# A change to a kernel

A Trainium2 kernel in raw Bass. Each change is traced through the code before it is run; then its result is given, and at the end why.

## The inputs

From the reference program:

~~~python
kernel_name = 'mk_lm_tower_d1_tok_ids768_r4_59d24d'
~~~

The reference program's inputs, by name, type and shape:

~~~text
x: int32 [8, 256]
L0_tok_color_W: float32 [4, 64]
L0_tok_shape_W: float32 [4, 64]
L0_tok_quantity_W: float32 [4, 64]
L0_tok_special_W: float32 [6, 192]
L0_attn_qkv_w: float32 [2304, 192]
L0_attn_proj_w: float32 [192, 768]
L0_attn_proj_b: float32 [192]
L0_attn_tab_kv: float32 [30, 64]
L0_attn_tab_kh: float32 [30, 64]
L0_attn_tab_vv: float32 [30, 64]
L0_attn_tab_vh: float32 [30, 64]
L0_ffn_in_weight: float32 [768, 192]
L0_ffn_in_bias: float32 [768]
L0_ffn_out_weight: float32 [768, 192]
~~~

## The kernel

This version passes the check below. Parts that the changes do not touch are left out, as marked.

~~~python
from contextlib import ExitStack
import math
import numpy as np
import concourse.bass as bass
from concourse import mybir
F32 = mybir.dt.float32
F32R = mybir.dt.float32r
I32 = mybir.dt.int32
ALU = mybir.AluOpType
ACT = mybir.ActivationFunctionType
AX = mybir.AxisListType
B, S, D = 8, 256, 192
H, DH = 12, 64
PAIRS = H // 2
HID = 768
DA, DB = 128, D - 128
TC = S // 128
SIDE = int((S - 1) ** 0.5)
ROWS = (S - 1) // SIDE
MAX_REL = 14
REL = ROWS + SIDE
AUG = DH + REL
NGRP = ROWS + SIDE
VOCAB = 70
EPS = 1e-5
SCALE = DH ** -0.5
RPT, CPT = 5, 5
R_TILES = [range(g, min(g + RPT, ROWS)) for g in range(0, ROWS, RPT)]
C_TILES = [range(g, g + CPT) for g in range(0, SIDE, CPT)]
RN, CN = PAIRS * SIDE, PAIRS * ROWS
NTOK = S * B
CHUNK = H * DH
def plan(with_tail, with_front):
    steps = [[] for _ in range(H)]
    def put(s, *tiles):
        steps[s] += tiles
    if with_tail:
        put(4, ("ra", 0), ("ra", 1), ("ra", 2))
        put(5, ("ra", 3))
        put(6, ("rc", 0))
        put(7, ("rc", 1))
        put(8, ("rc", 2))
        put(9, ("o", 0))
    if with_front:
        put(0, ("x", 0))
        put(1, ("k", 0), ("k", 1))
        put(2, ("k", 2), ("q", 0))
        put(3, ("q", 1), ("q", 2))
        put(5, ("a", 0), ("a", 1))
        put(6, ("a", 2), ("a", 3))
        put(7, ("b", 0), ("b", 1))
        put(8, ("b", 2))
        put(9, ("v", 0))
        put(10, ("v", 1))
        put(11, ("v", 2), ("v", 3))
    return steps
TILES = {"x": 1, "q": 3, "k": 3, "a": len(R_TILES), "b": len(C_TILES), "v": 4,
         "ra": len(R_TILES), "rc": len(C_TILES), "o": 1}
FRONT = ("x", "q", "k", "a", "b", "v")
MERGED = sum(TILES.values())
FRONT_DMAS = 6
G_BANKS = 4
ON_ACT = {"x", "q", "v"}
ON_DVE = {"x", "k", "a", "b", "v", "ra", "rc", "o"}
class Batch:
    def __init__(self, k, i=None):
        self.k, self.i = k, i
        self.par = k % 2
    def at(self, n, c=0):
        if self.i is None:
            return n * self.k + c
        return self.i * (2 * n) + (n * self.k + c)
    def half(self, n, c=0):
        if self.i is None:
            return n * (self.k // 2) + c
        return self.i * n + (n * (self.k // 2) + c)
    def after(self, d):
        return Batch(self.k + d, self.i)
    def exists(self, d):
        return self.i is not None or 0 <= self.k + d < B
TURN, WEIGH = 2, 3
def behind(b, s, lag, do):
    if lag <= s < H + lag:
        do(b, s - lag)
    elif s < lag and b.exists(-1):
        do(b.after(-1), H + s - lag)
def wait(eng, sem, value):
    if not isinstance(value, int) or value > 0:
        eng.wait_ge(sem, value)
def high_low(eng, low, whole, high):
    return eng.tensor_tensor(low, whole, high.bitcast(F32), ALU.subtract)
def build(nc, tok, etab, pe, qkw, proj_w, proj_b, key_rel, key_t0, val_rel, val_t0, key_hot, val_hot,
          ident_in, w1_in, b1_in, w2_in, out):
    with ExitStack() as ctx:
        def sb(name, shape, dt=F32):
            return ctx.enter_context(nc.sbuf_tensor(name, shape, dt))
        def sem(name):
            return ctx.enter_context(nc.semaphore(name))
        bank = [ctx.enter_context(nc.psum_tensor(f"bank{n}", [128, 512], F32)) for n in range(8)]
        score_bank, pt_bank, u_bank, g_bank = bank[0:2], bank[2], bank[3], bank[4:8]
# ... lines 101 to 104 left out
        wa_hi = sb("wa_hi", [DA, 3 * H * DH], F32R)
        wa_lo = sb("wa_lo", [DA, 3 * H * DH], F32R)
        wb_hi = sb("wb_hi", [2 * DB, 3 * H * DH], F32R)
        shared = sb("shared", [128, (NGRP + 1) * 128], F32R)
        val_sb, wb_lo = shared[0:2 * REL].bitcast(F32), shared[DB:128, 0:3 * H * DH]
        pw_sb = sb("pw_sb", [128, PAIRS, D])
        pb_sb = sb("pb_sb", [128, D])
        key_rel_sb = sb("key_rel_sb", [128, NGRP + 2, 64])
# ... lines 113 to 117 left out
        h_sb = sb("h_sb", [128, B * TC, D])
# ... lines 119 to 126 left out
        a_stage, b_stage = k_pair[0:64], k_pair[64:128]
        Q = [sb(f"Q{p}", [AUG, H, S]) for p in range(2)]
        K = [sb(f"K{p}", [128, H, S]) for p in range(2)]
# ... lines 130 to 136 left out
        P = [sb(f"P{p}", [128, TC, S]) for p in range(3)]
        PT_hi = [sb(f"PT_hi{p}", [128, TC, S], F32R) for p in range(2)]
        PT_lo = [sb(f"PT_lo{p}", [128, TC, S], F32R) for p in range(2)]
        OT = [sb(f"OT{p}", [128, PAIRS, S]) for p in range(2)]
        WT = [sb(f"WT{p}", [2 * REL, PAIRS, S]) for p in range(2)]
        etab_sb = OT[0][0:VOCAB].rearrange("p r s -> p (r s)")[:, 0:D]
        pe_sb = P[0][:].rearrange("p t s -> p (t s)")[:, 0:TC * D].rearrange("p (t d) -> p t d", t=TC)
        hot_sb = P[1][:].rearrange("p t s -> p (t s)")[:, 0:TC * REL].rearrange("p (t f) -> p t f", t=TC)
        raw = [t[:].rearrange("p h s -> p (h s)")[:, c:c + CHUNK]
               for t, chunks_in in ((K[1], 4), (OT[1], 2)) for c in range(0, chunks_in * CHUNK, CHUNK)]
        w1a_hi, w1b_hi = wa_hi[:, 0:HID], wa_hi[:, HID:2 * HID]
        w1a_lo, w1b_lo = wa_lo[:, 0:HID], wa_lo[:, HID:2 * HID]
        w2_sb = K[B % 2][:].rearrange("p h s -> p (h s)")[:, 0:HID // 128 * D].rearrange("p (m n) -> p m n", n=D)
        w1a_dram, w1b_dram, val_dram = (
            nc.dram_tensor(n, shape, F32, kind="Internal").ap() for n, shape in
            (("w1a_raw", (DA, HID)), ("w1b_raw", (2 * DB, HID)), ("val_raw", (2 * REL, (NGRP + 1) * 128))))
        gT = [t[:, :, :] for t in (q_pair, k_pair)]
        obuf = [OT[p][:, :, :].rearrange("p r s -> p (r s)")[:, 0:TC * D].rearrange("p (t d) -> p t d", t=TC)
                for p in range(2)]
        def load(name):
            return sem("ld_" + name)
        ld_tok, ld_emb, ld_rel, ld_hot, ld_hot_v, ld_proj, ld_b1 = map(
            load, ("tok", "emb", "rel", "hot", "hot_v", "proj", "b1"))
# ... lines 160 to 177 left out
        in_dram = sem("in_dram")
        ld_val = sem("ld_val")
        ld_w2 = sem("ld_w2")
        hot_placed = sem("hot_placed")
# ... lines 182 to 186 left out
        moved = {kind: sem("moved_" + kind) for kind in TILES}
# ... lines 188 to 199 left out
        pt_lo_ready = sem("pt_lo_ready")
        pv_done = sem("pv_done")
        ot_ready = sem("ot_ready")
        wt_ready = sem("wt_ready")
        fx_full = sem("fx_full")
        fx_hi = sem("fx_hi")
        fx_lo = sem("fx_lo")
        f1_full = sem("f1_full")
# ... lines 208 to 211 left out
        def in_order(b, steps, first, before):
            seq = list(before)
            out_steps = []
            for tl in steps:
                cur = []
                for kind, j in tl:
                    tb = b.after(1) if kind in FRONT else b.after(-1)
                    n = len(seq) - G_BANKS
                    cur.append((tb, kind, j, (first + n) % G_BANKS, seq[n]))
                    seq.append((tb, kind, j))
                out_steps.append(cur)
            return out_steps
        def tiles(b):
            first = FRONT_TILES if b.k == 0 else 2 * FRONT_TILES + (b.k - 1) * MERGED
            return in_order(b, plan(b.exists(-1), b.exists(1)), first, [(b, "v", j) for j in range(4)])
        FRONT_TILES = sum(TILES[k] for k in FRONT)
        first_front = in_order(Batch(-1), plan(False, True), 0, [None] * G_BANKS)
        tail = [(Batch(B - 2), kind, j) for step in plan(True, False) for kind, j in step]
        last_tail = in_order(Batch(B), plan(True, False),
                             2 * FRONT_TILES + (B - 2) * MERGED + len(tail), tail[-G_BANKS:])
        whole, upper, lower = slice(0, 128), slice(0, 64), slice(64, 128)
        chunks = []
        for part in (1, 0, 2):
# ... lines 235 to 240 left out
        def _(sp):
            sp.dma_start(tok_sb, tok.rearrange("b s -> (b s)").partition_broadcast(VOCAB)).then_inc(ld_tok, 16)
            sp.dma_start(etab_sb, etab).then_inc(ld_emb, 16)
            sp.dma_start(pe_sb, pe.rearrange("(t p) d -> p t d", p=128)).then_inc(ld_emb, 16)
            for n, (src, rows, *_) in enumerate(chunks):
                for dst in rows:
                    sp.dma_start(raw[n][dst], src).then_inc(raw_in[n], 16)
            sp.wait_ge(zeroed, 1)
            for e in range(2):
                r = slice(64 * e, 64 * e + 64)
                sp.dma_start(key_rel_sb[r, :, 32 * e:32 * e + 32], key_rel).then_inc(ld_rel, 16)
                sp.dma_start(key_t0_sb[r, :], key_t0).then_inc(ld_rel, 16)
            sp.dma_start(val_t0_sb[:], val_t0.rearrange("(o a) d -> o a d", o=1)).then_inc(ld_rel, 16)
            sp.dma_start(hot_sb, val_hot.rearrange("(t p) f -> p t f", p=128)).then_inc(ld_hot_v, 16)
            sp.dma_start(K[0][DH:AUG, :, :], key_hot.unsqueeze(1).to_broadcast([REL, H, S])).then_inc(ld_hot, 16)
            sp.dma_start(pb_sb[:], proj_b.partition_broadcast(128)).then_inc(ld_proj, 16)
            sp.dma_start(pw_sb[:], proj_w.rearrange("(r p) n -> p r n", p=128)).then_inc(ld_proj, 16)
            sp.dma_start(b1_sb[:], b1_in).then_inc(ld_b1, 16)
            for dst, src in ((val_dram, val_rel), (w1a_dram, w1_in[0:DA, :]),
                             (w1b_dram[0:DB, :], w1_in[DA:D, :]), (w1b_dram[DB:128, :], w1_in[DA:D, :])):
                sp.dma_start(dst, src).then_inc(in_dram, 16)
            sp.wait_ge(raw_lo, 4)
            sp.dma_start(K[1][DH:AUG, :, :], key_hot.unsqueeze(1).to_broadcast([REL, H, S])).then_inc(ld_hot, 16)
            def known(value):
                return value if isinstance(value, int) else sp.snap(value)
            def place_front(b):
                qk_used = known(b.at(H, -H))
                ready = [known(b.at(n, n)) for n in (TILES["q"], 1, TILES["a"], TILES["b"])]
                wait(sp, scores_ready, qk_used)
                for src, dst, staged, n, sent in ((k_pair, K, k_ready, ready[1], k_sent),
                                                  (q_pair, Q, moved["q"], ready[0], front_dma)):
                    sp.wait_ge(staged, n)
                    for e in range(2):
                        sp.dma_start(dst[b.par][0:DH, e::2, :], src[64 * e:64 * e + 64, :, :]).then_inc(sent, 16)
                for src, kind, r0, n, ev in ((a_stage, "a", DH, ROWS, ready[2]), (b_stage, "b", DH + ROWS, SIDE, ready[3])):
                    sp.wait_ge(moved[kind], ev)
                    for e in range(2):
                        sp.dma_start(Q[b.par][r0:r0 + n, e::2, :], src[32 * e:32 * e + n, :, :]).then_inc(front_dma, 16)
            place_front(Batch(0))
            sp.wait_ge(in_dram, 64)
            sp.dma_start(val_sb, val_dram).then_inc(ld_val, 16)
            for k in range(1, B):
                place_front(Batch(k))
            sp.wait_ge(scores_ready, H * (B - 1))
            sp.dma_start(w2_sb, w2_in.rearrange("(m p) n -> p m n", p=128)).then_inc(ld_w2, 16)
            sp.wait_ge(filled["v"], TILES["v"] * B)
            for src, dst in ((w1a_dram, w1a_lo), (w1b_dram, w1b_lo)):
                sp.dma_start(dst.bitcast(F32), src).then_inc(ffn_raw, 16)
            with sp.Fori(0, B // 2) as i:
                for p in range(2):
                    sent, at = known(i + 1), known(Batch(p, i).at(1))
                    sp.wait_ge(o_ready[p], sent)
                    sp.dma_start(out[bass.ds(at, 1), :, :].rearrange("b (t p) d -> p (b t) d", p=128),
                                 obuf[p]).then_inc(o_sent[p], 16)
            for p in range(2):
                sp.wait_ge(o_sent[p], 16 * (B // 2))
        @block.gpsimd
        def _(pool):
            pool.iota(iota_i[:], [[0, 1]], base=0, channel_multiplier=1).then_inc(iota_done, 1)
            pool.memset(key_rel_sb[:], 0.0).then_inc(zeroed, 1)
            for n, (_, _, hi, lo, rows) in enumerate(chunks):
                pool.wait_ge(raw_hi, n + 1)
                if n > 0:
                    pool.wait_ge(raw_lo, n)
                high_low(pool, lo, raw[n][rows], hi[rows]).then_inc(raw_lo, 1)
            pool.wait_ge(raw_lo, len(chunks))
            pool.wait_ge(ld_hot_v, 16)
            for p in range(2):
                for t in range(TC):
                    pool.tensor_copy(V_hi[p][:, t, :, DH:AUG],
                                     hot_sb[:, t, :].unsqueeze(1).to_broadcast([128, H, REL])).then_inc(hot_placed, 1)
            def add_bias(b):
                pool.wait_ge(hn_ready, b.at(1, 1))
                o = h_sb[:, bass.ds(b.at(TC), TC), :]
                pool.tensor_tensor(o, o, pb_sb[:].unsqueeze(1).to_broadcast([128, TC, D]),
                                   ALU.add).then_inc(bias_added, 1)
            def scale(b, h):
                pool.wait_ge(rden_ready, b.at(H, h + 1))
                pool.tensor_tensor(P[h % 3][:], P[h % 3][:], rden[:, h % 4, :].unsqueeze(2).to_broadcast([128, TC, S]),
                                   ALU.mult).then_inc(probs_scaled, 1)
            def batch(b):
                for h in range(H):
                    scale(b, h)
                    if h == 1 and b.exists(1):
                        add_bias(b.after(1))
            def split_w1(n, hi, lo):
                if n == 0:
                    pool.wait_ge(ffn_raw, 32)
                pool.tensor_copy(hi, lo.bitcast(F32)).then_inc(ffn_hi, 1)
                pool.wait_ge(ffn_hi, n + 1)
                high_low(pool, lo, lo.bitcast(F32), hi).then_inc(ffn_split, 1)
            pool.wait_ge(ld_proj, 32)
            add_bias(Batch(0))
            batch(Batch(0))
            with pool.Fori(0, (B - 2) // 2) as i:
                batch(Batch(1, i))
                batch(Batch(2, i))
            for h in range(H):
                scale(Batch(B - 1), h)
                if h == 5:
                    split_w1(0, w1a_hi, w1a_lo)
                if h == 7:
                    split_w1(1, w1b_hi, w1b_lo)
        def split_x(eng, on_act, b, G, hi_sem, hi_count):
            p = b.par
            if on_act:
                eng.activation(x_hi[:], G[:, :].rearrange("p (a s) -> p a s", a=2), ACT.Copy).then_inc(hi_sem, 1)
            else:
                eng.wait_ge(hi_sem, hi_count)
                high_low(eng, x_hi[0:DB, 1, :], G[0:DB, S:2 * S], x_hi[0:DB, 1, :])
        def evacuate(eng, on_act, b, kind, j, bk):
            G = g_bank[bk]
            p = b.par
            eng.wait_ge(filled[kind], b.at(TILES[kind], j + 1))
            def copy(dst, src, scale=1.0):
                if on_act:
                    return eng.activation(dst, src, ACT.Copy, scale=scale)
                if scale != 1.0:
                    return eng.tensor_scalar(dst, src, scale, None, ALU.mult)
                return eng.tensor_copy(dst, src)
            if kind == "x" and on_act:
                wait(eng, filled["v"], b.at(4))
            if j == 0 and kind in ("q", "k"):
                wait(eng, front_dma, b.at(16 * FRONT_DMAS))
            if j == 0 and kind == "a":
                eng.wait_ge(k_sent, b.at(32, 32))
            if j == 0 and kind == "v" and on_act:
                wait(eng, pv_done, b.at(H, -H))
            if kind == "ra" and j == 0:
                eng.wait_ge(ot_ready, b.at(H, H))
            if kind == "rc" and j == 0:
                eng.wait_ge(moved["ra"], b.at(TILES["ra"], TILES["ra"]))
            if kind in ("q", "k"):
                dst = {"q": q_pair, "k": k_pair}[kind]
                ins = copy(dst[:, 2 * j:2 * j + 2, :], G[:, :].rearrange("p (r s) -> p r s", r=2),
# ... lines 376 to 381 left out
            elif kind == "v":
# ... lines 383 to 389 left out
                if t == 0:
                    v0 = whole_v[0:1]
                    eng.tensor_tensor(v0, v0, val_t0s[0:1, :].unsqueeze(1).to_broadcast([1, 6, DH]),
                                      ALU.add).then_inc(v0_added, 1)
                eng.wait_ge(moved_hi["v"], b.at(TILES["v"], j + 1))
                ins = high_low(eng, V_lo[p][:, t, heads, :], whole_v, hi)
            elif kind == "o":
                o = h_sb[:, bass.ds(b.at(TC), TC), :]
                ins = eng.tensor_tensor(o, G[:, 0:TC * D].rearrange("p (t d) -> p t d", t=TC), o, ALU.add)
            elif kind in ("a", "ra"):
                g = R_TILES[j]
                n = len(g)
                dst, src = (a_stage, G[0:64]) if kind == "a" else (OT[p][:], G[:])
                dst_g = dst[:, :, 1 + SIDE * g[0]:1 + SIDE * (g[0] + n)]
                src_g = src[:, 0:n * RN].rearrange("p (q r) -> p r q", r=PAIRS)
                ins = copy(dst_g, src_g) if kind == "a" else eng.tensor_tensor(dst_g, src_g, dst_g, ALU.add)
                if j == len(R_TILES) - 1:
                    c0 = n * RN
                    if kind == "a":
                        copy(a_stage[:, :, 0], G[0:64, c0:c0 + PAIRS])
                        ins = copy(b_stage[:, :, 0], G[0:64, c0 + PAIRS:c0 + 2 * PAIRS])
                    else:
                        ins = eng.tensor_tensor(OT[p][:, :, 0], G[:, c0:c0 + PAIRS], OT[p][:, :, 0], ALU.add)
            elif kind in ("b", "rc"):
                g = C_TILES[j]
                dst, src = (b_stage, G[0:64]) if kind == "b" else (OT[p][:], G[:])
                dst_g = dst[:, :, 1:S].rearrange("p r (a c) -> p r c a", c=SIDE)[:, :, g[0]:g[0] + CPT, :]
                src_g = src[:, 0:CPT * CN].rearrange("p (c a r) -> p r c a", c=CPT, r=PAIRS)
                ins = copy(dst_g, src_g) if kind == "b" else eng.tensor_tensor(dst_g, src_g, dst_g, ALU.add)
            ins.then_inc(moved[kind], 1)
        @block.scalar
        def _(act):
            act.dma_start(ident[:], ident_in).then_inc(ld_emb, 16)
            def split(n):
                act.wait_ge(raw_in[n], 16 * len(chunks[n][1]))
                act.activation(chunks[n][2], raw[n], ACT.Copy).then_inc(raw_hi, 1)
            def std(r):
                act.wait_ge(mv_done, r + 1)
                act.activation(rstd[:, passes[r]], mv[:, passes[r], 1], ACT.Sqrt, bias=eps_sb[:, 0:1]).then_inc(std_done, 1)
# ... lines 429 to 443 left out
            def move_pt(b, h):
                act.wait_ge(pt_full, b.at(H, h + 1))
                wait(act, pv_done, b.at(H, h - 1))
                act.activation(PT_hi[h % 2][:], pt_bank[:, :].rearrange("p (k q) -> p k q", k=TC),
                               ACT.Copy).then_inc(pt_hi_ready, 1)
            def move_ot(b, h):
                act.wait_ge(pv_done, b.at(H, h + 1))
                act.activation(OT[b.par][DH * (h % 2):DH * (h % 2) + DH, h // 2, :],
                               u_bank[0:DH, 0:S], ACT.Copy).then_inc(ot_ready, 1)
            def side(tl):
                for tb, kind, j, bk, _ in tl:
                    if kind in ON_ACT:
                        evacuate(act, True, tb, kind, j, bk)
            def batch(b):
                for s, tl in enumerate(tiles(b)):
                    behind(b, s, TURN, move_pt)
                    exps(b, s)
                    behind(b, s, WEIGH, move_ot)
                    side(tl)
# ... lines 463 to 476 left out
            def high_x(b):
                act.wait_ge(fx_full, b.at(1, 1))
                wait(act, f1_full, b.at(3))
                split_x(act, True, b, bank[6], fx_hi, None)
            def gelu(b):
                wait(act, f2_full, b.at(1, -1))
                for m in range(HID // 128):
                    if m % 2 == 0:
                        act.wait_ge(f1_full, b.at(3, m // 2 + 1))
                    act.activation(gT[b.par][:, m, :], bank[3 * b.par + m // 2][:, (m % 2) * S:(m % 2) * S + S],
                                   ACT.Gelu, bias=b1_sb[:, m:m + 1]).then_inc(g_ready, 1)
            def block_ff(b):
                high_x(b)
                gelu(b)
# ... lines 491 to 501 left out
        def _(dve):
# ... lines 503 to 510 left out
            def moments(b):
                for t in range(TC):
                    ins = dve.bn_stats(stats[:, bass.ds(b.at(TC, t), 1), :].rearrange("p a d -> p (a d)"),
                                       h_sb[:, bass.ds(b.at(TC, t), 1), :].rearrange("p a d -> p (a d)"))
                ins.then_inc(stats_done, 1)
            def aggregate(r):
                dve.wait_ge(stats_done, (1, B, 2 * B - 1, 2 * B)[r])
                for t in range(passes[r].start, passes[r].stop):
                    ins = dve.bn_aggr(mv[:, t, :], stats[:, t, :])
                ins.then_inc(mv_done, 1)
            def invert_std(r):
                dve.wait_ge(std_done, r + 1)
                dve.reciprocal(rstd[:, passes[r]], rstd[:, passes[r]]).then_inc(rstd_done, 1)
                dve.wait_ge(rstd_done, r + 1)
            def normalise(b, turned, done):
                wait(dve, turned, b.at(1))
                for t in range(TC):
                    n = bass.ds(b.at(TC, t), 1)
                    ins = dve.tensor_scalar(hn[:, t, :], h_sb[:, n, :].rearrange("p a d -> p (a d)"),
                                            mv[:, n, 0], rstd[:, n], ALU.subtract, ALU.mult)
                ins.then_inc(done, 1)
# ... lines 532 to 550 left out
            def maxima(b, h):
                dve.wait_ge(scores_ready, b.at(H, h + 1))
                dve.tensor_reduce(negmax[:, h % 4, :], score_bank[h % 2][:, :].rearrange("p (t s) -> p t s", t=TC),
                                  AX.X, ALU.max, negate=True).then_inc(negmax_ready, 1)
            def invert_sums(b, h):
                dve.wait_ge(probs_ready, b.at(H, h + 1))
                dve.reciprocal(rden[:, h % 4, :], den[:, h % 4, :]).then_inc(rden_ready, 1)
            def low_pt(b, h):
                dve.wait_ge(pt_hi_ready, b.at(H, h + 1))
                high_low(dve, PT_lo[h % 2][:], pt_bank[:, :].rearrange("p (k q) -> p k q", k=TC),
                         PT_hi[h % 2][:]).then_inc(pt_lo_ready, 1)
            def move_wt(b, h):
                dve.wait_ge(pv_done, b.at(H, h + 1))
                dve.tensor_copy(WT[b.par][REL * (h % 2):REL * (h % 2) + REL, h // 2, :],
                                u_bank[DH:AUG, 0:S]).then_inc(wt_ready, 1)
            def side(tl):
                for tb, kind, j, bk, _ in tl:
                    if kind == "o":
                        dve.wait_ge(bias_added, tb.at(1, 1))
                    if kind in ON_DVE:
                        evacuate(dve, False, tb, kind, j, bk)
                    if kind == "o":
                        dve.wait_ge(moved["o"], tb.at(1, 1))
                        moments(tb)
                    if kind == "k" and j == PAIRS // 2 - 1:
                        dve.wait_ge(moved["k"], tb.at(TILES["k"], TILES["k"]))
                        dve.tensor_scalar(k_pair[:, :, 0], k_pair[:, :, 0], key_t0s[:, 0:1], None,
                                          ALU.add).then_inc(k_ready, 1)
            def batch(b):
                for s, tl in enumerate(tiles(b)):
                    maxima(b, s)
                    behind(b, s, 1, invert_sums)
                    if s == 0 and b.exists(1):
                        normalise(b.after(1), filled["x"], hn_ready)
                    behind(b, s, TURN, low_pt)
                    behind(b, s, WEIGH, move_wt)
                    side(tl)
# ... lines 588 to 600 left out
            def results(b):
                p = b.par
                dve.wait_ge(f2_full, b.at(1, 1))
                wait(dve, o_sent[p], b.half(16))
                dve.tensor_tensor(obuf[p], bank[7][:, 0:TC * D].rearrange("p (t d) -> p t d", t=TC),
                                  h_sb[:, bass.ds(b.at(TC), TC), :], ALU.add).then_inc(o_ready[p], 1)
            def norm_block(b):
                normalise(b, fx_full, fn_ready)
            def low_x(b):
                split_x(dve, False, b, bank[6], fx_hi, b.at(1, 1))
                high_low(dve, x_lo[:], bank[6][:, 0:S], x_hi[:, 0, :]).then_inc(fx_lo, 1)
            def block_ff(b):
                if b.exists(2):
                    norm_block(b.after(2))
                    low_x(b.after(2))
                results(b)
# ... lines 617 to 636 left out
        def _(pe_):
# ... lines 638 to 679 left out
            def values(b, h):
                if h == 0:
                    pe_.wait_ge(moved["v"], b.at(TILES["v"], TILES["v"]))
                wait(pe_, ot_ready, b.at(H, h))
                wait(pe_, wt_ready, b.at(H, h))
                pe_.wait_ge(pt_lo_ready, b.at(H, h + 1))
                p, U = b.par, u_bank[:, 0:S]
                for k in range(TC):
                    mm(U[0:AUG], V_hi[p][:, k, h, :], PT_hi[h % 2][:, k, :], start=(k == 0), stop=False)
                    mm(U[0:DH], V_lo[p][:, k, h, :], PT_hi[h % 2][:, k, :], start=False, stop=False)
                    ins = mm(U[0:AUG], V_hi[p][:, k, h, :], PT_lo[h % 2][:, k, :], start=False, stop=(k == TC - 1))
                ins.then_inc(pv_done, 1)
            def by_query(t):
                return t[:, :, :].rearrange("p r s -> p s r")
            def rel_values(out_t, p, g, queries):
                return mm(out_t, val_sb[:, g * 128:g * 128 + 128], by_query(WT[p])[:, queries, :],
                          start=True, stop=True)
            def static_first(b):
                return b.i is None and b.k == 0
            def fill(b, kind, j, bk, before):
                G = g_bank[bk]
# ... lines 701 to 735 left out
                    for m, g in enumerate(C_TILES[j]):
                        ins = mm(G[0:64, m * CN:m * CN + CN], key_rel_sb[:, ROWS + g, :],
                                 by_query(q_pair)[:, 1 + g:S:SIDE, :], start=True, stop=True)
                elif kind == "ra":
                    if j == 0:
                        pe_.wait_ge(wt_ready, b.at(H, H))
                    for m, g in enumerate(R_TILES[j]):
                        ins = rel_values(G[:, m * RN:m * RN + RN], p, g, slice(1 + SIDE * g, 1 + SIDE * g + SIDE))
                    if j == len(R_TILES) - 1:
                        c0 = len(R_TILES[j]) * RN
                        ins = rel_values(G[:, c0:c0 + PAIRS], p, NGRP, slice(0, 1))
                elif kind == "rc":
                    for m, g in enumerate(C_TILES[j]):
                        ins = rel_values(G[:, m * CN:m * CN + CN], p, ROWS + g, slice(1 + g, S, SIDE))
                elif kind == "o":
                    if j == 0:
                        pe_.wait_ge(moved["rc"], b.at(3, 3))
                    for t in range(TC):
                        for r in range(PAIRS):
                            ins = mm(G[:, t * D:t * D + D], OT[p][:, r, t * 128:t * 128 + 128], pw_sb[:, r, :],
                                     start=(r == 0), stop=(r == PAIRS - 1))
                ins.then_inc(filled[kind], 1)
            def side(tl):
                for tile in tl:
                    fill(*tile)
            def batch(b):
                for s, tl in enumerate(tiles(b)):
                    scores(b, s)
                    behind(b, s, TURN, turn_p)
                    behind(b, s, WEIGH, values)
                    side(tl)
            pe_.wait_ge(h_ready, B)
            for tl in first_front:
                side(tl)
            pe_.wait_ge(ld_hot, 32)
            pe_.wait_ge(hot_placed, 2 * TC)
            batch(Batch(0))
            pe_.wait_ge(ld_val, 16)
            pe_.wait_ge(ld_proj, 32)
            with pe_.Fori(0, (B - 2) // 2) as i:
                batch(Batch(1, i))
# ... lines 777 to 782 left out
            def turn_block(b):
                pe_.wait_ge(fn_ready, b.at(1, 1))
                wait(pe_, fx_lo, b.at(1))
                turn_x(bank[6]).then_inc(fx_full, 1)
            def hidden(b):
                pe_.wait_ge(fx_lo, b.at(1, 1))
                wait(pe_, g_ready, b.at(6, -6))
                for m in range(HID // 128):
                    ins = project(bank[3 * b.par + m // 2][:, (m % 2) * S:(m % 2) * S + S], False,
                                  slice(0, S), w_in, slice(m * 128, m * 128 + 128))
                    if m % 2 == 1:
                        ins.then_inc(f1_full, 1)
            def outputs(b):
                pe_.wait_ge(g_ready, b.at(6, 6))
                wait(pe_, o_ready[1 - b.par], b.half(1, b.par))
                for t in range(TC):
                    for m in range(HID // 128):
                        ins = mm(bank[7][:, t * D:t * D + D], gT[b.par][:, m, t * 128:t * 128 + 128], w2_sb[:, m, :],
                                 start=(m == 0), stop=(m == HID // 128 - 1))
                ins.then_inc(f2_full, 1)
            def block_ff(b):
                if b.exists(2):
                    turn_block(b.after(2))
                outputs(b)
                if b.exists(2):
                    hidden(b.after(2))
            pe_.wait_ge(moved["o"], B - 1)
            turn_block(Batch(0))
            behind(last, H + 2, WEIGH, values)
            pe_.wait_ge(ffn_split, 2)
            hidden(Batch(0))
            for tl in last_tail:
                side(tl)
            turn_block(Batch(1))
            hidden(Batch(1))
            pe_.wait_ge(ld_w2, 16)
            pe_.wait_ge(moved["o"], B)
            for p in range(2):
                block_ff(Batch(p))
            with pe_.Fori(0, B // 2 - 2) as i:
# ... lines 823 to 826 left out
def rel_windows(table, n):
    q, k = np.arange(n)[:, None], np.arange(n)[None, :]
    return table[np.clip(k - q, -MAX_REL, MAX_REL) + MAX_REL + 1]
def kernel(**inputs):
# ... lines 831 to 845 left out
    val_rel = np.zeros((NGRP + 1, REL, DH), np.float32)
    val_rel[:ROWS, :ROWS] = rel_windows(a["tab_vv"], ROWS)
    val_rel[ROWS:NGRP, ROWS:] = rel_windows(a["tab_vh"], SIDE)
    val_rel[NGRP, :ROWS] = a["tab_vv"][0]
    val_rel[NGRP, ROWS:] = a["tab_vh"][0]
    val_pairs = np.zeros((NGRP + 1, 2 * REL, 2 * DH), np.float32)
    val_pairs[:, :REL, :DH] = val_rel
    val_pairs[:, REL:, DH:] = val_rel
    token = np.arange(1, S)
    hot = np.zeros((S, REL), np.float32)
    hot[token, (token - 1) // SIDE] = 1.0
    hot[token, ROWS + (token - 1) % SIDE] = 1.0
    arrays = {
# ... lines 859 to 863 left out
        "proj_b": a["proj_b"],
        "key_rel": key_rel.transpose(2, 0, 1),
        "key_t0": np.stack([a["tab_kv"][0], a["tab_kh"][0]], axis=1),
        "val_rel": val_pairs.transpose(1, 0, 2).reshape(2 * REL, -1),
        "val_t0": np.stack([a["tab_vv"][0], a["tab_vh"][0]]),
        "key_hot": hot.T,
        "val_hot": hot,
# ... lines 871 to 877 left out
    args = [nc.dram_tensor("in_" + k, v.shape, mybir.dt.from_np(v.dtype), kind="ExternalInput").ap()
            for k, v in arrays.items()]
    args.append(nc.dram_tensor("out", (B, S, D), F32, kind="ExternalOutput").ap())
# ... lines 881 to 884 left out
~~~

## The check

Each version is built for the chip and then run in the instruction-level simulator with its race detector on. The run must end, and the outputs must be finite and agree with the reference within bounds. A version can fail by a data race, a semaphore race, a deadlock, NaN or inf, wrong values, a read of memory that it has not written, or a refusal by the build. The simulator fills memory that was never written with NaN and refuses most reads of bytes that still belong to an earlier tile.

## Change 1, to the kernel above

~~~diff
--- before.py
+++ after.py
@@ -11,6 +11,7 @@
 AX = mybir.AxisListType
 B, S, D = 8, 256, 192
 H, DH = 12, 64
+HALF = H // 2
 PAIRS = H // 2
 HID = 768
 DA, DB = 128, D - 128
@@ -35,12 +36,15 @@
     def put(s, *tiles):
         steps[s] += tiles
     if with_tail:
-        put(4, ("ra", 0), ("ra", 1), ("ra", 2))
-        put(5, ("ra", 3))
-        put(6, ("rc", 0))
-        put(7, ("rc", 1))
-        put(8, ("rc", 2))
-        put(9, ("o", 0))
+        put(4, ("r1", 0), ("r1", 1), ("r1", 2), ("r1", 3))
+        put(5, ("c1", 0))
+        put(6, ("c1", 1))
+        put(7, ("c1", 2))
+        put(8, ("o", 0))
+        put(9, ("o", 1))
+    put(9, ("r0", 0), ("r0", 1))
+    put(10, ("r0", 2), ("r0", 3), ("c0", 0))
+    put(11, ("c0", 1), ("c0", 2))
     if with_front:
         put(0, ("x", 0))
         put(1, ("k", 0), ("k", 1))
@@ -55,13 +59,16 @@
         put(11, ("v", 2), ("v", 3))
     return steps
 TILES = {"x": 1, "q": 3, "k": 3, "a": len(R_TILES), "b": len(C_TILES), "v": 4,
-         "ra": len(R_TILES), "rc": len(C_TILES), "o": 1}
+         "r0": len(R_TILES), "c0": len(C_TILES), "r1": len(R_TILES), "c1": len(C_TILES), "o": TC}
 FRONT = ("x", "q", "k", "a", "b", "v")
+TAIL = ("r1", "c1", "o")
+FRONT_TILES = sum(TILES[k] for k in FRONT)
+OWN_TILES = TILES["r0"] + TILES["c0"]
 MERGED = sum(TILES.values())
 FRONT_DMAS = 6
 G_BANKS = 4
 ON_ACT = {"x", "q", "v"}
-ON_DVE = {"x", "k", "a", "b", "v", "ra", "rc", "o"}
+ON_DVE = {"x", "k", "a", "b", "v", "r0", "c0", "r1", "c1", "o"}
 class Batch:
     def __init__(self, k, i=None):
         self.k, self.i = k, i
@@ -105,8 +112,8 @@
         wa_hi = sb("wa_hi", [DA, 3 * H * DH], F32R)
         wa_lo = sb("wa_lo", [DA, 3 * H * DH], F32R)
         wb_hi = sb("wb_hi", [2 * DB, 3 * H * DH], F32R)
-        shared = sb("shared", [128, (NGRP + 1) * 128], F32R)
-        val_sb, wb_lo = shared[0:2 * REL].bitcast(F32), shared[DB:128, 0:3 * H * DH]
+        wb_lo = sb("wb_lo", [2 * DB, 3 * H * DH], F32R)[DB:2 * DB]
+        val_sb = sb("val_sb", [3 * REL, (NGRP + 1) * DH], F32R)
         pw_sb = sb("pw_sb", [128, PAIRS, D])
         pb_sb = sb("pb_sb", [128, D])
         key_rel_sb = sb("key_rel_sb", [128, NGRP + 2, 64])
@@ -138,18 +145,18 @@
         PT_hi = [sb(f"PT_hi{p}", [128, TC, S], F32R) for p in range(2)]
         PT_lo = [sb(f"PT_lo{p}", [128, TC, S], F32R) for p in range(2)]
         OT = [sb(f"OT{p}", [128, PAIRS, S]) for p in range(2)]
-        WT = [sb(f"WT{p}", [2 * REL, PAIRS, S]) for p in range(2)]
+        WT = [sb(f"WT{f}", [3 * REL, HALF, S], F32R) for f in range(2)]
         etab_sb = OT[0][0:VOCAB].rearrange("p r s -> p (r s)")[:, 0:D]
         pe_sb = P[0][:].rearrange("p t s -> p (t s)")[:, 0:TC * D].rearrange("p (t d) -> p t d", t=TC)
         hot_sb = P[1][:].rearrange("p t s -> p (t s)")[:, 0:TC * REL].rearrange("p (t f) -> p t f", t=TC)
         raw = [t[:].rearrange("p h s -> p (h s)")[:, c:c + CHUNK]
                for t, chunks_in in ((K[1], 4), (OT[1], 2)) for c in range(0, chunks_in * CHUNK, CHUNK)]
+        val_raw = K[1][0:3 * REL].rearrange("p h s -> p (h s)")[:, 0:(NGRP + 1) * DH]
         w1a_hi, w1b_hi = wa_hi[:, 0:HID], wa_hi[:, HID:2 * HID]
         w1a_lo, w1b_lo = wa_lo[:, 0:HID], wa_lo[:, HID:2 * HID]
         w2_sb = K[B % 2][:].rearrange("p h s -> p (h s)")[:, 0:HID // 128 * D].rearrange("p (m n) -> p m n", n=D)
-        w1a_dram, w1b_dram, val_dram = (
-            nc.dram_tensor(n, shape, F32, kind="Internal").ap() for n, shape in
-            (("w1a_raw", (DA, HID)), ("w1b_raw", (2 * DB, HID)), ("val_raw", (2 * REL, (NGRP + 1) * 128))))
+        w1a_dram, w1b_dram = (nc.dram_tensor(n, shape, F32, kind="Internal").ap() for n, shape in
+                              (("w1a_raw", (DA, HID)), ("w1b_raw", (2 * DB, HID))))
         gT = [t[:, :, :] for t in (q_pair, k_pair)]
         obuf = [OT[p][:, :, :].rearrange("p r s -> p (r s)")[:, 0:TC * D].rearrange("p (t d) -> p t d", t=TC)
                 for p in range(2)]
@@ -200,7 +207,9 @@
         pt_lo_ready = sem("pt_lo_ready")
         pv_done = sem("pv_done")
         ot_ready = sem("ot_ready")
+        wt_hi_ready = sem("wt_hi_ready")
         wt_ready = sem("wt_ready")
+        val_split = sem("val_split")
         fx_full = sem("fx_full")
         fx_hi = sem("fx_hi")
         fx_lo = sem("fx_lo")
@@ -215,20 +224,27 @@
             for tl in steps:
                 cur = []
                 for kind, j in tl:
-                    tb = b.after(1) if kind in FRONT else b.after(-1)
+                    tb = b.after(1) if kind in FRONT else b.after(-1) if kind in TAIL else b
                     n = len(seq) - G_BANKS
                     cur.append((tb, kind, j, (first + n) % G_BANKS, seq[n]))
                     seq.append((tb, kind, j))
                 out_steps.append(cur)
             return out_steps
         def tiles(b):
-            first = FRONT_TILES if b.k == 0 else 2 * FRONT_TILES + (b.k - 1) * MERGED
-            return in_order(b, plan(b.exists(-1), b.exists(1)), first, [(b, "v", j) for j in range(4)])
-        FRONT_TILES = sum(TILES[k] for k in FRONT)
-        first_front = in_order(Batch(-1), plan(False, True), 0, [None] * G_BANKS)
-        tail = [(Batch(B - 2), kind, j) for step in plan(True, False) for kind, j in step]
-        last_tail = in_order(Batch(B), plan(True, False),
-                             2 * FRONT_TILES + (B - 2) * MERGED + len(tail), tail[-G_BANKS:])
+            if b.i is None and b.k == 0:
+                first, before = FRONT_TILES, [(b, "v", j) for j in range(4)]
+            else:
+                first = 2 * FRONT_TILES + OWN_TILES + (b.k - 1) * MERGED
+                before = [(b.after(-1), "c0", 1), (b.after(-1), "c0", 2), (b, "v", 2), (b, "v", 3)]
+            return in_order(b, plan(b.exists(-1), b.exists(1)), first, before)
+        first_front = [[tile for tile in tl if tile[1] in FRONT]
+                       for tl in in_order(Batch(-1), [[t for t in tl if t[0] in FRONT] for tl in plan(False, True)],
+                                          0, [None] * G_BANKS)]
+        beside_last = [(Batch(B - 1 if kind in ("r0", "c0") else B - 2), kind, j)
+                       for step in plan(True, False) for kind, j in step]
+        last_tail = in_order(Batch(B), [[t for t in tl if t[0] in TAIL] for tl in plan(True, False)],
+                             2 * FRONT_TILES + OWN_TILES + (B - 2) * MERGED + len(beside_last),
+                             beside_last[-G_BANKS:])
         whole, upper, lower = slice(0, 128), slice(0, 64), slice(64, 128)
         chunks = []
         for part in (1, 0, 2):
@@ -256,11 +272,12 @@
             sp.dma_start(pb_sb[:], proj_b.partition_broadcast(128)).then_inc(ld_proj, 16)
             sp.dma_start(pw_sb[:], proj_w.rearrange("(r p) n -> p r n", p=128)).then_inc(ld_proj, 16)
             sp.dma_start(b1_sb[:], b1_in).then_inc(ld_b1, 16)
-            for dst, src in ((val_dram, val_rel), (w1a_dram, w1_in[0:DA, :]),
+            for dst, src in ((w1a_dram, w1_in[0:DA, :]),
                              (w1b_dram[0:DB, :], w1_in[DA:D, :]), (w1b_dram[DB:128, :], w1_in[DA:D, :])):
                 sp.dma_start(dst, src).then_inc(in_dram, 16)
             sp.wait_ge(raw_lo, 4)
-            sp.dma_start(K[1][DH:AUG, :, :], key_hot.unsqueeze(1).to_broadcast([REL, H, S])).then_inc(ld_hot, 16)
+            for n in range(3):
+                sp.dma_start(val_raw[REL * n:REL * n + REL], val_rel).then_inc(ld_val, 16)
             def known(value):
                 return value if isinstance(value, int) else sp.snap(value)
             def place_front(b):
@@ -277,13 +294,14 @@
                     for e in range(2):
                         sp.dma_start(Q[b.par][r0:r0 + n, e::2, :], src[32 * e:32 * e + n, :, :]).then_inc(front_dma, 16)
             place_front(Batch(0))
-            sp.wait_ge(in_dram, 64)
-            sp.dma_start(val_sb, val_dram).then_inc(ld_val, 16)
+            sp.wait_ge(val_split, 2)
+            sp.dma_start(K[1][DH:AUG, :, :], key_hot.unsqueeze(1).to_broadcast([REL, H, S])).then_inc(ld_hot, 16)
             for k in range(1, B):
                 place_front(Batch(k))
             sp.wait_ge(scores_ready, H * (B - 1))
             sp.dma_start(w2_sb, w2_in.rearrange("(m p) n -> p m n", p=128)).then_inc(ld_w2, 16)
             sp.wait_ge(filled["v"], TILES["v"] * B)
+            sp.wait_ge(in_dram, 48)
             for src, dst in ((w1a_dram, w1a_lo), (w1b_dram, w1b_lo)):
                 sp.dma_start(dst.bitcast(F32), src).then_inc(ffn_raw, 16)
             with sp.Fori(0, B // 2) as i:
@@ -309,6 +327,12 @@
                 for t in range(TC):
                     pool.tensor_copy(V_hi[p][:, t, :, DH:AUG],
                                      hot_sb[:, t, :].unsqueeze(1).to_broadcast([128, H, REL])).then_inc(hot_placed, 1)
+            pool.wait_ge(ld_val, 48)
+            pool.tensor_copy(val_sb[:], val_raw).then_inc(val_split, 1)
+            pool.wait_ge(val_split, 1)
+            high_low(pool, val_sb[2 * REL:3 * REL], val_raw[2 * REL:3 * REL],
+                     val_sb[2 * REL:3 * REL]).then_inc(val_split, 1)
+            pool.wait_ge(val_split, 2)
             def add_bias(b):
                 pool.wait_ge(hn_ready, b.at(1, 1))
                 o = h_sb[:, bass.ds(b.at(TC), TC), :]
@@ -366,10 +390,11 @@
                 eng.wait_ge(k_sent, b.at(32, 32))
             if j == 0 and kind == "v" and on_act:
                 wait(eng, pv_done, b.at(H, -H))
-            if kind == "ra" and j == 0:
-                eng.wait_ge(ot_ready, b.at(H, H))
-            if kind == "rc" and j == 0:
-                eng.wait_ge(moved["ra"], b.at(TILES["ra"], TILES["ra"]))
+            if kind in ("r0", "r1") and j == 0:
+                eng.wait_ge(ot_ready, b.at(H, HALF if kind == "r0" else H))
+            if kind in ("c0", "c1") and j == 0:
+                rows = "r" + kind[1]
+                eng.wait_ge(moved[rows], b.at(TILES[rows], TILES[rows]))
             if kind in ("q", "k"):
                 dst = {"q": q_pair, "k": k_pair}[kind]
                 ins = copy(dst[:, 2 * j:2 * j + 2, :], G[:, :].rearrange("p (r s) -> p r s", r=2),
@@ -394,28 +419,39 @@
                 eng.wait_ge(moved_hi["v"], b.at(TILES["v"], j + 1))
                 ins = high_low(eng, V_lo[p][:, t, heads, :], whole_v, hi)
             elif kind == "o":
-                o = h_sb[:, bass.ds(b.at(TC), TC), :]
-                ins = eng.tensor_tensor(o, G[:, 0:TC * D].rearrange("p (t d) -> p t d", t=TC), o, ALU.add)
-            elif kind in ("a", "ra"):
+                o = h_sb[:, bass.ds(b.at(TC, j), 1), :].rearrange("p t d -> p (t d)")
+                ins = eng.tensor_tensor(o, G[:, 0:D], o, ALU.add)
+            elif kind == "a":
                 g = R_TILES[j]
                 n = len(g)
-                dst, src = (a_stage, G[0:64]) if kind == "a" else (OT[p][:], G[:])
-                dst_g = dst[:, :, 1 + SIDE * g[0]:1 + SIDE * (g[0] + n)]
-                src_g = src[:, 0:n * RN].rearrange("p (q r) -> p r q", r=PAIRS)
-                ins = copy(dst_g, src_g) if kind == "a" else eng.tensor_tensor(dst_g, src_g, dst_g, ALU.add)
+                ins = copy(a_stage[:, :, 1 + SIDE * g[0]:1 + SIDE * (g[0] + n)],
+                           G[0:64, 0:n * RN].rearrange("p (q r) -> p r q", r=PAIRS))
                 if j == len(R_TILES) - 1:
                     c0 = n * RN
-                    if kind == "a":
-                        copy(a_stage[:, :, 0], G[0:64, c0:c0 + PAIRS])
-                        ins = copy(b_stage[:, :, 0], G[0:64, c0 + PAIRS:c0 + 2 * PAIRS])
+                    copy(a_stage[:, :, 0], G[0:64, c0:c0 + PAIRS])
+                    ins = copy(b_stage[:, :, 0], G[0:64, c0 + PAIRS:c0 + 2 * PAIRS])
+            elif kind == "b":
+                g = C_TILES[j]
+                ins = copy(b_stage[:, :, 1:S].rearrange("p r (a c) -> p r c a", c=SIDE)[:, :, g[0]:g[0] + CPT, :],
+                           G[0:64, 0:CPT * CN].rearrange("p (c a r) -> p r c a", c=CPT, r=PAIRS))
+            else:
+                pair = slice(int(kind[1]) * HALF // 2, (int(kind[1]) + 1) * HALF // 2)
+                for e in range(2):
+                    o = OT[p][DH * e:DH * e + DH, pair, :]
+                    if kind[0] == "r":
+                        g = R_TILES[j]
+                        n = len(g)
+                        dst = o[:, :, 1 + SIDE * g[0]:1 + SIDE * (g[0] + n)]
+                        src = G[0:DH, 0:n * RN].rearrange("p (q r e) -> p e r q", r=HALF // 2, e=2)[:, e]
                     else:
-                        ins = eng.tensor_tensor(OT[p][:, :, 0], G[:, c0:c0 + PAIRS], OT[p][:, :, 0], ALU.add)
-            elif kind in ("b", "rc"):
-                g = C_TILES[j]
-                dst, src = (b_stage, G[0:64]) if kind == "b" else (OT[p][:], G[:])
-                dst_g = dst[:, :, 1:S].rearrange("p r (a c) -> p r c a", c=SIDE)[:, :, g[0]:g[0] + CPT, :]
-                src_g = src[:, 0:CPT * CN].rearrange("p (c a r) -> p r c a", c=CPT, r=PAIRS)
-                ins = copy(dst_g, src_g) if kind == "b" else eng.tensor_tensor(dst_g, src_g, dst_g, ALU.add)
+                        g = C_TILES[j]
+                        dst = o[:, :, 1:S].rearrange("p r (a c) -> p r c a", c=SIDE)[:, :, g[0]:g[0] + CPT, :]
+                        src = G[0:DH, 0:CPT * CN].rearrange("p (c a r e) -> p e r c a", c=CPT, r=HALF // 2, e=2)[:, e]
+                    ins = eng.tensor_tensor(dst, src, dst, ALU.add)
+                    if kind[0] == "r" and j == len(R_TILES) - 1:
+                        c0 = n * RN
+                        ins = eng.tensor_tensor(o[:, :, 0], G[0:DH, c0:c0 + HALF].rearrange("p (r e) -> p e r", e=2)[:, e],
+                                                o[:, :, 0], ALU.add)
             ins.then_inc(moved[kind], 1)
         @block.scalar
         def _(act):
@@ -448,6 +484,9 @@
                                ACT.Copy).then_inc(pt_hi_ready, 1)
             def move_ot(b, h):
                 act.wait_ge(pv_done, b.at(H, h + 1))
+                for r0 in (0, 2 * REL):
+                    ins = act.activation(WT[h // HALF][r0:r0 + REL, h % HALF, :], u_bank[DH:AUG, 0:S], ACT.Copy)
+                ins.then_inc(wt_hi_ready, 1)
                 act.activation(OT[b.par][DH * (h % 2):DH * (h % 2) + DH, h // 2, :],
                                u_bank[0:DH, 0:S], ACT.Copy).then_inc(ot_ready, 1)
             def side(tl):
@@ -560,17 +599,18 @@
                 high_low(dve, PT_lo[h % 2][:], pt_bank[:, :].rearrange("p (k q) -> p k q", k=TC),
                          PT_hi[h % 2][:]).then_inc(pt_lo_ready, 1)
             def move_wt(b, h):
-                dve.wait_ge(pv_done, b.at(H, h + 1))
-                dve.tensor_copy(WT[b.par][REL * (h % 2):REL * (h % 2) + REL, h // 2, :],
-                                u_bank[DH:AUG, 0:S]).then_inc(wt_ready, 1)
+                dve.wait_ge(wt_hi_ready, b.at(H, h + 1))
+                w = WT[h // HALF]
+                high_low(dve, w[REL:2 * REL, h % HALF, :], u_bank[DH:AUG, 0:S],
+                         w[2 * REL:3 * REL, h % HALF, :]).then_inc(wt_ready, 1)
             def side(tl):
                 for tb, kind, j, bk, _ in tl:
-                    if kind == "o":
+                    if kind == "o" and j == 0:
                         dve.wait_ge(bias_added, tb.at(1, 1))
                     if kind in ON_DVE:
                         evacuate(dve, False, tb, kind, j, bk)
-                    if kind == "o":
-                        dve.wait_ge(moved["o"], tb.at(1, 1))
+                    if kind == "o" and j == TC - 1:
+                        dve.wait_ge(moved["o"], tb.at(TC, TC))
                         moments(tb)
                     if kind == "k" and j == PAIRS // 2 - 1:
                         dve.wait_ge(moved["k"], tb.at(TILES["k"], TILES["k"]))
@@ -691,8 +731,8 @@
                 ins.then_inc(pv_done, 1)
             def by_query(t):
                 return t[:, :, :].rearrange("p r s -> p s r")
-            def rel_values(out_t, p, g, queries):
-                return mm(out_t, val_sb[:, g * 128:g * 128 + 128], by_query(WT[p])[:, queries, :],
+            def rel_values(out_t, f, g, queries):
+                return mm(out_t, val_sb[:, g * DH:g * DH + DH], by_query(WT[f])[:, queries, :],
                           start=True, stop=True)
             def static_first(b):
                 return b.i is None and b.k == 0
@@ -736,24 +776,24 @@
                     for m, g in enumerate(C_TILES[j]):
                         ins = mm(G[0:64, m * CN:m * CN + CN], key_rel_sb[:, ROWS + g, :],
                                  by_query(q_pair)[:, 1 + g:S:SIDE, :], start=True, stop=True)
-                elif kind == "ra":
+                elif kind[0] == "r":
+                    f = int(kind[1])
                     if j == 0:
-                        pe_.wait_ge(wt_ready, b.at(H, H))
+                        pe_.wait_ge(wt_ready, b.at(H, HALF * (f + 1)))
                     for m, g in enumerate(R_TILES[j]):
-                        ins = rel_values(G[:, m * RN:m * RN + RN], p, g, slice(1 + SIDE * g, 1 + SIDE * g + SIDE))
+                        ins = rel_values(G[0:DH, m * RN:m * RN + RN], f, g, slice(1 + SIDE * g, 1 + SIDE * g + SIDE))
                     if j == len(R_TILES) - 1:
                         c0 = len(R_TILES[j]) * RN
-                        ins = rel_values(G[:, c0:c0 + PAIRS], p, NGRP, slice(0, 1))
-                elif kind == "rc":
+                        ins = rel_values(G[0:DH, c0:c0 + HALF], f, NGRP, slice(0, 1))
+                elif kind[0] == "c":
                     for m, g in enumerate(C_TILES[j]):
-                        ins = rel_values(G[:, m * CN:m * CN + CN], p, ROWS + g, slice(1 + g, S, SIDE))
+                        ins = rel_values(G[0:DH, m * CN:m * CN + CN], int(kind[1]), ROWS + g, slice(1 + g, S, SIDE))
                 elif kind == "o":
                     if j == 0:
-                        pe_.wait_ge(moved["rc"], b.at(3, 3))
-                    for t in range(TC):
-                        for r in range(PAIRS):
-                            ins = mm(G[:, t * D:t * D + D], OT[p][:, r, t * 128:t * 128 + 128], pw_sb[:, r, :],
-                                     start=(r == 0), stop=(r == PAIRS - 1))
+                        pe_.wait_ge(moved["c1"], b.at(TILES["c1"], TILES["c1"]))
+                    for r in range(PAIRS):
+                        ins = mm(G[:, 0:D], OT[p][:, r, j * 128:j * 128 + 128], pw_sb[:, r, :],
+                                 start=(r == 0), stop=(r == PAIRS - 1))
                 ins.then_inc(filled[kind], 1)
             def side(tl):
                 for tile in tl:
@@ -767,10 +807,11 @@
             pe_.wait_ge(h_ready, B)
             for tl in first_front:
                 side(tl)
+            pe_.wait_ge(ld_hot, 16)
+            pe_.wait_ge(hot_placed, 2 * TC)
+            pe_.wait_ge(val_split, 2)
+            batch(Batch(0))
             pe_.wait_ge(ld_hot, 32)
-            pe_.wait_ge(hot_placed, 2 * TC)
-            batch(Batch(0))
-            pe_.wait_ge(ld_val, 16)
             pe_.wait_ge(ld_proj, 32)
             with pe_.Fori(0, (B - 2) // 2) as i:
                 batch(Batch(1, i))
@@ -806,7 +847,7 @@
                 outputs(b)
                 if b.exists(2):
                     hidden(b.after(2))
-            pe_.wait_ge(moved["o"], B - 1)
+            pe_.wait_ge(moved["o"], TC * (B - 1))
             turn_block(Batch(0))
             behind(last, H + 2, WEIGH, values)
             pe_.wait_ge(ffn_split, 2)
@@ -816,7 +857,7 @@
             turn_block(Batch(1))
             hidden(Batch(1))
             pe_.wait_ge(ld_w2, 16)
-            pe_.wait_ge(moved["o"], B)
+            pe_.wait_ge(moved["o"], TC * B)
             for p in range(2):
                 block_ff(Batch(p))
             with pe_.Fori(0, B // 2 - 2) as i:
@@ -848,9 +889,6 @@
     val_rel[ROWS:NGRP, ROWS:] = rel_windows(a["tab_vh"], SIDE)
     val_rel[NGRP, :ROWS] = a["tab_vv"][0]
     val_rel[NGRP, ROWS:] = a["tab_vh"][0]
-    val_pairs = np.zeros((NGRP + 1, 2 * REL, 2 * DH), np.float32)
-    val_pairs[:, :REL, :DH] = val_rel
-    val_pairs[:, REL:, DH:] = val_rel
     token = np.arange(1, S)
     hot = np.zeros((S, REL), np.float32)
     hot[token, (token - 1) // SIDE] = 1.0
@@ -864,7 +902,7 @@
         "proj_b": a["proj_b"],
         "key_rel": key_rel.transpose(2, 0, 1),
         "key_t0": np.stack([a["tab_kv"][0], a["tab_kh"][0]], axis=1),
-        "val_rel": val_pairs.transpose(1, 0, 2).reshape(2 * REL, -1),
+        "val_rel": val_rel.transpose(1, 0, 2).reshape(REL, -1),
         "val_t0": np.stack([a["tab_vv"][0], a["tab_vh"][0]]),
         "key_hot": hot.T,
         "val_hot": hot,
~~~

### Trace

1. Hunks in order.
- `HALF = 6`.
- `plan`: `ra/rc/o` become `r1/c1` and two `o`; unconditional `r0/c0` at steps 9 to 11. `TILES`, `TAIL`, counts and `ON_DVE` follow.
- SBUF: `shared` is split into `wb_lo` and `val_sb`. `WT` becomes two halves of [96, 6, 256] F32R. `val_raw` aliases K[1]; `val_dram` goes.
- Semaphores `wt_hi_ready` and `val_split`; new bank order in `tiles` and `last_tail`.
- SP: three `val_rel` loads into K[1]; the K[1] hot load moves behind `val_split`; `in_dram` target is 48.
- Pool: splits the value table.
- `evacuate`: new r/c/o. ACT writes WT high parts, DVE the low part.
- PE: K=96 `rel_values`, per-half waits, `o` per token tile, and `ld_hot` waited at 16 and later 32.
- Host: `val_rel` is unpaired.

2. Sizes. SIDE is 15, ROWS 17, REL 32, NGRP 32. R_TILES hold 5, 5, 5, 2 groups and C_TILES hold 5 each. RN=90, CN=102. A half has 6 heads, so RN and CN still fit: 5·90=450, 5·102=510, and the last r tile 180+6. All stay within 512 fp32 columns.

3. Space. `shared` was 33·128·4 = 16896 B. `wb_lo` is 9216 and `val_sb` 8448, together 17664, so growth is 768 B. WT stays at 6144 B per tile. Several allocations are left out, so the total cannot be formed.

4. Bank order. FRONT_TILES=1+3+3+4+3+4=18, OWN=7, MERGED=34. Batch 0 starts at 18 and uses 25 tiles, ending at 43; batch 1 starts at `2 * FRONT_TILES + OWN_TILES` = 43. A loop trip advances 68, and 68 mod 4 = 0. Step 11 lists c0 1, c0 2, v 2, v 3, which is `before`. Batch 7 starts at 247 and has 16 tiles; the last four are r0 3, c0 0, c0 1, c0 2 of B-1, as `beside_last[-G_BANKS:]` gives. The order agrees.

5. Is WT[0] overwritten while r0/c0 read it? r0/c0 of b are issued by PE at steps 9 to 11 of b. WT[0] is rewritten after `act.wait_ge(pv_done, b.at(H, h + 1))` for head 0 of b+1, whose values matmuls are issued at step 3 of b+1. The Trainium skill's page on TensorE says matmuls complete in program order, so that wait covers the reads. For WT[1], r1/c1 run at steps 4 to 7 and head 6 is weighed at step 9. Both halves close.

6. Is WT complete before r0? `pe_.wait_ge(wt_ready, b.at(H, HALF * (f + 1)))` asks for 6 of batch 0; values(0,5) is at step 8 and r0 at step 9. DVE raises `wt_ready` only after `wt_hi_ready`, raised on ACT's second write. r1 asks for 12; head 11 is weighed at step 2 of the next batch. No deadlock appears here.

7. Do ACT and DVE collide in `u_bank`? ACT reads partitions 64:96 twice, raises `wt_hi_ready`, then reads 0:64. DVE reads 64:96 only after that semaphore. The remaining overlap is quadrants 0 and 1 against quadrant 2, which the Trainium skill's PSUM page measured as clean. PE reuses the bank after both `ot_ready` and `wt_ready`.

8. Arithmetic. WT rows are high, low, high. `val_sb` rows are high, high, low after Pool's copy and `high_low` on 64:96. The contraction gives high·high + low·high + high·low. Columns are query-major with head = 2r+e inside; `"p (q r e) -> p e r q"` sends these to pair 3f+r, partitions 64e. The c form matches, with 1+14+15·16=255 the last query. Values agree.

9. OT. r0's DVE add waits for `ot_ready` 6 and touches pairs 0:3, while ACT goes on with pairs 3:6. c0 waits for moved r0 = 4 per batch. `o` waits for c1=3 and reads both halves. `moments` waits for `TC` increments. PE's 14 and 16 fit two `o` tiles per batch.

10. `val_raw` in K[1]. It covers columns 0:2112 of rows 0:96, over the four raw chunks; `sp.wait_ge(raw_lo, 4)` frees them. Pool waits for all 48 of `ld_val`. Writes to K[1] by the hot load and by `place_front(Batch(1))` follow `sp.wait_ge(val_split, 2)`. The data accesses are ordered. Pool reaches `val_split` without needing `place_front(Batch(0))`.

11. `ld_hot`. First increment source: `sp.dma_start(K[0][DH:AUG, :, :], ...).then_inc(ld_hot, 16)`. Second: the K[1] hot load, same semaphore. PE formerly waited for the sum, 32; now it does `pe_.wait_ge(ld_hot, 16)` before `batch(Batch(0))`. Can the second DMA contribute to that 16? SP issues it after `place_front(Batch(0))` and `val_split` 2. The first needs front tiles of batch 0, filled by PE before its wait; the second is raised by Pool before its work on batch 0. Neither needs PE to have passed the `ld_hot` wait.

12. Could something prove the first DMA finished before the second is issued? SP has no printed wait on `ld_hot`; `ld_hot_v` counts the other hot table and `ld_val` other transfers. Queue order does not help: the Trainium skill's DMA page says completion is not FIFO per issuing engine, and that two DMAs in flight on one semaphore let early engine increments of the later one fill the count. Then 16 can be reached with part of K[0]'s rows 64:96 missing, and batch 0's scores read them. In ordinary timing the first load is long done, so values would be right, but the wait is met by increments that nothing separates.

13. Other partial DMA waits for comparison: `ld_val` 48, `in_dram` 48, `ffn_raw` 32 and `ld_proj` 32 are full sums. `k_sent` waits for 32 per batch, and the next batch's sends depend on evacuations behind that wait. `ld_hot` at 16 stands alone.

14. Weighing. Banks, WT reuse, the table split and the index maps close on printed lines. The open place is `pe_.wait_ge(ld_hot, 16)` with the unordered K[1] load on the same semaphore. Its ambiguity holds in the graph whatever the timing, and a race detector should meet it around the start of batch 0, before any value differs. The data race on K[0] is a consequence. The forecast is a semaphore race.

Verdict before the run: it fails with a semaphore race (chance of passing: 27 in 100).

### Result

The version failed with a data race.

~~~text
PsumBankConflict: PSUM bank conflict (core 0): DVE READ(bank6) and the earlier PE WRITE(bank6) both use PSUM bank 6, partitions 0-31, and nothing orders them: the earlier instruction is PE instruction #2794 and engine DVE is only synchronized with PE instructions through #2782.
Prior Instruction I-4673 :  PE Matmult out=[dt.float32@bank6_set+384:[[512, 64], [1, 128]]] in=[dt.float32@ident_set:[[128, 128], [1, 128]], dt.float32@hn_set+320:[[384, 128], [1, 64]]] start_tensor_calc=True stop_tensor_calc=True is_transpose=True tile_size=(128, 64) tile_position=(0, 0)  update:S[fx_full]++1
Current Instruction I-2455 : DVE TensorTensor wait:S[filled_o]>=15 out=[dt.float32@h_sb_set+2688:[[3072, 128], [1, 192]]] in=[dt.float32@bank6_set:[[512, 128], [1, 192]], dt.float32@h_sb_set+2688:[[3072, 128], [1, 192]]] op=AluOpType.add  update:S[moved_o]++1
~~~

## Trying a fix

PE #2794 updates `fx_full`: the last transpose of `turn_block(Batch(1))` into bank 6. DVE, synchronized with PE only through #2782, waits `filled_o` >= 15: tile o 0 of batch 7, in `last_tail`. That list starts at 36+7+204+16 = 263; o 0 is its eighth tile, so (263+7) mod 4 = 2, bank 6, and o 1 takes bank 7. Before the change, the single o sat at 207 mod 4 = 3, and PE's wait for `rc` freed bank 6. Splitting o and recounting banks set it off: `moved["c1"]` does not cover o 0. PE must see 15 `moved["o"]` increments before `turn_block(Batch(1))`; waiting there keeps the bank order. At `turn_block(Batch(0))`, c0 2 also holds bank 6; left-out `values` of head 10 likely cover it through `pt_lo_ready`.

~~~diff
--- before.py
+++ after.py
@@ -855,4 +855,5 @@
             for tl in last_tail:
                 side(tl)
+            pe_.wait_ge(moved["o"], TC * B - 1)
             turn_block(Batch(1))
             hidden(Batch(1))
~~~

DVE raises `moved["o"]` to 15 after reading bank 6, so the transposes follow it. The sixteenth increment comes later on the same engine and cannot be miscounted. A deadlock would need DVE to wait for Batch(1)'s `fx_full` before that read, but then it would be synchronized beyond #2782. Bank 7 keeps its wait for 16. Later blocks and final values remain unproved, a moderate risk. Chance of passing: 88 in 100.

The patched version passed the check.

The pass confirms that the patched version runs and agrees with the reference here; no chip ran it. The patch cures the fault: PE's wait for 15 covers `("o", 0)`'s read. `turn_block(Batch(0))` stays as it was: that `pt_lo_ready` covers `("c0", 2)` is a guess at left-out lines. If none of them orders that read before the transposes, a wait on `moved["c0"]` there would.

## Why change 1 failed

Accesses by two engines to one PSUM bank and quadrant need an order between them: the message shows it, and the Trainium skill's PSUM page states it. Before the change `pe_.wait_ge(moved["rc"], b.at(3, 3))` supplied it. By that page a chip raises `PSUM_COLLISION` and may read wrong data when the two accesses meet in time. Without an order the transposes can also overwrite the sums before DVE reads them.

The trace in hindsight. Step 4 stopped short. Its counts are true, but it ended with "The order agrees" and never compared the last tail's banks with the fixed target, `turn_x(bank[6])`. Step 9 passed the wait counts with "PE's 14 and 16 fit two `o` tiles", without asking which bank each count frees. Step 14's statement that the banks "close on printed lines" is false. Computing 270 mod 4 beside `turn_block(Batch(1))` showed an unprotected tile.

The same omission left a second place unexamined: beside the last batch `("c0", 2)` is 262, also bank 6, while `turn_block(Batch(0))` waits for 14 `o` moves. The patched version keeps that wait and passed, so this check needs no more there. Which left-out line, if any, gives the order is not shown.

Step 14's forecast of a report on `ld_hot`, resting on steps 11 and 12, was wrong. The patched version keeps `pe_.wait_ge(ld_hot, 16)` and both loads. Step 12 set `ld_val` aside as counting other transfers, yet those loads are issued on SP after the first hot load, and the second waits for them through `val_split`. All have 32 outer rows, so by the Trainium skill's DMA page each spreads over 16 engines, where a semaphore increment lands after that engine's earlier writes. That points to the first load having landed before the second is issued. An increment that is ordered after those a wait counts cannot stand in for them, so the wait for 16 would be sound; no run tested this alone.

Step 10 has a slip that changes nothing: the 2112 columns of `val_raw` lie over the first three raw chunks of 768 columns, not over four. The wait for `raw_lo` at 4 covers those three.

To carry over. When a change alters tile counts or order in a rotating set of PSUM banks, recompute which tile occupies each bank at the hand-over to code that names a bank directly, and check that some wait, there or earlier, orders that tile's last reader before the new write.
